# A change to a kernel

A Trainium2 kernel in Tile for eight cores. Each change is traced through the code before it is run; then its result is given, and at the end why.

## The inputs

From the reference program:

~~~python
kernel_name = 'mk_conv_seq_d1_conv_nchw256_40551f'
~~~

The reference program's inputs, by name, type and shape, before any split over the cores:

~~~text
x: bfloat16 [16, 256, 96, 96]
L0_conv_prototypes: bfloat16 [1, 16, 256]
L0_conv_pos_embed: bfloat16 [1, 256, 64, 64]
L0_conv_q_w: bfloat16 [256, 256]
L0_conv_q_b: bfloat16 [256]
L0_conv_k_w: bfloat16 [256, 256]
L0_conv_k_b: bfloat16 [256]
L0_conv_v_w: bfloat16 [256, 256]
L0_conv_v_b: bfloat16 [256]
L0_conv_out_w: bfloat16 [256, 256]
L0_conv_out_b: bfloat16 [256]
L0_conv_dw_w: bfloat16 [256, 1, 3, 3]
L0_conv_bn_g: bfloat16 [256]
L0_conv_bn_b: bfloat16 [256]
L0_conv_bn_mean: bfloat16 [256]
L0_conv_bn_var: bfloat16 [256]
L0_conv_gn_g: bfloat16 [256]
L0_conv_gn_b: bfloat16 [256]
~~~

## The kernel

This version passes the check below.

~~~python
import numpy as np
import ml_dtypes
import concourse.bass as bass
from concourse import mybir
from concourse.expressions_rust import smax, smin
from concourse.libnrt import PhysicalAddress
from concourse.replica_groups import get_dma_mask_from_physical, logical_to_physical_core_id
BF = mybir.dt.bfloat16
F32 = mybir.dt.float32
ACT = mybir.ActivationFunctionType
ALU = mybir.AluOpType
AX = mybir.AxisListType
ET = mybir.EngineType
NCORES = 8
B, C, H, W, P = 16, 256, 96, 96, 16
HW = H * W
AB = [1, 2, 3, 4, 5, 6, 7, 8, 0]
NA = len(AB)
SR = H // NCORES
SP_ = SR * W
NR = 16
UQ = HW // 2
DEPTH = 3
EPS = 1e-5
SCALE = C ** -0.5
def input_shard_spec():
    return {}
def _consts():
    ident = np.eye(128, dtype=np.float32)
    s0 = np.zeros((128, 98), np.float32)
    s1 = np.zeros((128, 98), np.float32)
    for w in range(96):
        s0[w, w + 1] = 1
        s1[w, w] = 1
    u6 = np.zeros((128, 96), np.float32)
    for w in range(96):
        k, r = divmod(w, 3)
        for j, v in {0: ((2 * k - 1, 1), (2 * k, 5)), 1: ((2 * k, 3), (2 * k + 1, 3)),
                     2: ((2 * k + 1, 5), (2 * k + 2, 1))}[r]:
            u6[min(max(j, 0), 63), w] += v
    e = np.zeros((128, 2, 256), np.float32)
    mo = np.zeros((128, 2), np.float32)
    for j in range(2):
        for r in range(4):
            dy = r - j
            for p in range(P):
                if 0 <= dy <= 2:
                    e[dy * 3 + 0, j, r * 16 + p] = 1
                    e[dy * 3 + 1, j, 64 + r * 16 + p] = 1
                    e[dy * 3 + 2, j, 128 + r * 16 + p] = 1
                if dy == 1:
                    mo[64 + r * 16 + p, j] = 1
    cb = np.concatenate([ident, s0, s1, u6, e.reshape(128, 512)], axis=1).astype(ml_dtypes.bfloat16)
    blk = np.kron(np.eye(4, dtype=np.float32), np.ones((32, 32), np.float32)) / (32.0 * HW)
    cf = np.concatenate([blk, mo], axis=1).astype(np.float32)
    m = np.ones((8, 14), np.float32)
    m[0, 0] = 0
    m[7, 13] = 0
    return cb, cf, m
def kernel(tc, ins, outs):
    nc = tc.nc
    out = outs[0]
    x = ins["x"]
    I = {k[len("L0_conv_"):]: v for k, v in ins.items() if k.startswith("L0_conv_")}
    cbn, cfn, mn = _consts()
    cb_d = nc.inline_tensor(cbn, name="cst_b")
    cf_d = nc.inline_tensor(cfn, name="cst_f")
    m_d = nc.inline_tensor(mn, name="cst_m")
    from contextlib import ExitStack
    with ExitStack() as es:
        sb = es.enter_context(tc.sbuf_pool(name="sb", bufs=1))
        wk = es.enter_context(tc.sbuf_pool(name="wk", bufs=2))
        pcv = es.enter_context(tc.psum_pool(name="pcv", bufs=2))
        py = es.enter_context(tc.psum_pool(name="py", bufs=2))
        pm = es.enter_context(tc.psum_pool(name="pm", bufs=2))
        slots = [sb.tile([128, HW], BF, name=f"slot{k}") for k in range(NR // 4)]
        xB = sb.tile([128, 2, HW], BF, name="xB")
        xA = [sb.tile([128, 2, 14, W], BF, name=f"xA{b}") for b in range(NA)]
        stx = [sb.tile([128, 16], F32, name=f"stx{b}") for b in range(NA)]
        rst = [sb.tile([128, 8, 16], F32, name=f"rst{b}") for b in range(NA)]
        PLA = sb.tile([96, 15, 16], BF, name="PLA")
        PLB = sb.tile([96, 8, SR * 16], BF, name="PLB")
        cb = sb.tile([128, cbn.shape[1]], BF, name="cb")
        cf = sb.tile([128, cfn.shape[1]], F32, name="cf")
        mA = sb.tile([96, 14], F32, name="mA")
        prot = sb.tile([16, C], BF, name="prot")
        imB = sb.tile([128, 48, 98], BF, name="imB")
        scratch, off = imB[:].rearrange("p a b -> p (a b)"), [0]
        def carve(*shape):
            n = int(np.prod(shape))
            v = scratch[:, off[0]:off[0] + n]
            off[0] += n + n % 2
            if len(shape) == 2:
                return v.rearrange("p (a b) -> p a b", b=shape[1])
            return v.rearrange("p (a b c) -> p a b c", b=shape[1], c=shape[2])
        kw, qw, vw, ow = carve(2, C), carve(2, C), carve(2, C), carve(2, C)
        posA = carve(2, 10, 64)
        Msb, owT = carve(2, C), carve(2, C)
        dwr = sb.tile([128, 2, 9], BF, name="dwr")
        obr = sb.tile([1, C], BF, name="obr")
        names = ["k_b", "q_b", "v_b", "bn_g", "bn_b", "bn_mean", "bn_var", "gn_g", "gn_b"]
        vc = sb.tile([128, len(names), 2], BF, name="vc")
        ident, S0, S1, U6 = cb[:, 0:128], cb[0:96, 128:226], cb[0:96, 226:324], cb[0:64, 324:420]
        E = [cb[0:9, 420 + 256 * j:676 + 256 * j] for j in range(2)]
        blk, mo = cf[:, 0:128], [cf[:, 128 + j:129 + j] for j in range(2)]
        xr = x.rearrange("b (h p) r w -> b p h r w", p=128)
        xrow = x.rearrange("b c r w -> (b c r) w")
        posr = I["pos_embed"].rearrange("o (h p) i j -> (o p) h i j", p=128)
        w2 = lambda n: I[n].rearrange("(h p) e -> p h e", p=128)
        v2 = lambda n: I[n].rearrange("(h p) -> p h", p=128)
        nc.sync.dma_start(out=kw, in_=w2("k_w"))
        nc.scalar.dma_start(out=qw, in_=w2("q_w"))
        nc.scalar.dma_start(out=cb[:], in_=cb_d[:, :])
        nc.scalar.dma_start(out=ow, in_=w2("out_w"))
        pida = nc.scalar.partition_id()
        nc.sync.dma_start(out=prot[:], in_=I["prototypes"][0])
        pid = nc.sync.partition_id()
        nc.sync.dma_start(out=posA[:, :, 1:9, :], in_=posr[:, :, bass.ds(pid * 8, 8), :])
        nc.scalar.dma_start(out=posA[:, :, 0:1, :], in_=posr[:, :, bass.ds(smax(pida * 8 - 1, 0), 1), :])
        nc.scalar.dma_start(out=posA[:, :, 9:10, :], in_=posr[:, :, bass.ds(smin(pida * 8 + 8, 63), 1), :])
        nc.scalar.dma_start(out=vw, in_=w2("v_w"))
        def load_strip(b):
            if AB[b]:
                src = xrow[bass.ds(pid * SR + (AB[b] * C * H - 1), C * H), :].rearrange("(h p r) w -> p h r w", p=128, r=H)
                nc.sync.dma_start(out=xA[b][:], in_=src[:, :, 0:14, :])
            else:
                top = smax(pid * SR - 1, 0)
                bot = smin(pid * SR + SR, H - 1)
                nc.sync.dma_start(out=xA[b][:, :, 1:13, :], in_=xr[0][:, :, bass.ds(pid * SR, SR), :])
                nc.sync.dma_start(out=xA[b][:, :, 0:1, :], in_=xr[0][:, :, bass.ds(top, 1), :])
                nc.sync.dma_start(out=xA[b][:, :, 13:14, :], in_=xr[0][:, :, bass.ds(bot, 1), :])
        load_strip(0)
        nc.sync.dma_start(out=mA[:], in_=m_d[bass.ds(pid, 1), :].broadcast_to([96, 14]))
        with nc.allow_non_contiguous_dma("vectors"):
            order = ["k_b", "q_b", "v_b", "out_b", "dw_w", "bn_var", "bn_g", "bn_mean", "bn_b", "gn_g", "gn_b"]
            for n in order:
                if n == "out_b":
                    nc.gpsimd.dma_start(out=obr[:], in_=I["out_b"].rearrange("(o c) -> o c", o=1))
                elif n == "dw_w":
                    nc.gpsimd.dma_start(out=dwr[:], in_=I["dw_w"].rearrange("(h p) o a b -> p h (o a b)", p=128))
                else:
                    nc.gpsimd.dma_start(out=vc[:, names.index(n), :], in_=v2(n))
        nc.sync.dma_start(out=cf[:], in_=cf_d[:, :])
        for b in range(1, NA):
            load_strip(b)
        mhalf = sb.tile([128, 2], F32, name="mhalf")
        nc.vector.memset(mhalf[:], -0.5)
        ENG = {ET.PE, ET.DVE, ET.Activation, ET.Pool}
        es.enter_context(tc.manual_schedule(engines=ENG))
        ones = sb.tile([1, 128], BF, name="ones")
        zw = sb.tile([128, 2, 384], BF, name="zw")
        e0 = sb.tile([1, 2], F32, name="e0")
        nc.vector.memset(zw[:], 0.0)
        nc.vector.memset(ones[:], 1.0)
        nc.vector.memset(e0[:], 0.0)
        for b in range(NA):
            nc.vector.memset(stx[b][:], 0.0)
        nc.scalar.activation(out=e0[:], in_=e0[:], func=ACT.Exp)
        warm = py.tile([128, 512], F32, name="yp")
        def busy(n):
            for k in range(n):
                nc.tensor.matmul(warm[:], lhsT=zw[:, 0, 0:128], rhs=zw[:].rearrange("p a b -> p (a b)")[:, 0:512], start=True, stop=True)
        kb_bc = sb.tile([128, 2, 16], BF, name="kb_bc")
        vb_bc = sb.tile([128, 2, 128], BF, name="vb_bc")
        protT = sb.tile([128, 2, 16], BF, name="protT")
        protR = sb.tile([128, 2, 8, 16], BF, name="protR")
        AT = sb.tile([128, 2, 16], BF, name="AT")
        Mq = sb.tile([128, 2], BF, name="Mq")
        a0 = sb.tile([1, 16], BF, name="a0")
        M2 = sb.tile([128, 2, C], BF, name="M2")
        vf = sb.tile([128, len(names), 2], F32, name="vf")
        inv = sb.tile([128, 2], F32, name="inv")
        beta = sb.tile([128, 2], F32, name="beta")
        dws = sb.tile([128, 2, 9], BF, name="dws")
        dwT = sb.tile([9, C], BF, name="dwT")
        VR = sb.tile([128, C], F32, name="VR")
        GA = sb.tile([64, 160], BF, name="GA")
        t6 = sb.tile([96, 5, 2, 16], F32, name="t6")
        t3 = sb.tile([96, 4, 16], F32, name="t3")
        busy(7)
        t = pm.tile([128, 2, 16], BF, name="pm")
        for h in range(2):
            nc.tensor.transpose(t[:, h, :], prot[:, h * 128:(h + 1) * 128], ident[0:16, 0:16])
        nc.vector.tensor_copy(out=protT[:], in_=t[:])
        nc.vector.tensor_copy(out=kb_bc[:], in_=vc[:, 0, :].unsqueeze(2).broadcast_to([128, 2, 16]))
        tM = pcv.tile([128, 2, 512], F32, name="cv")
        for h in range(2):
            for d in range(2):
                nc.tensor.matmul(tM[:, h, 0:C], lhsT=kw[:, d, h * 128:(h + 1) * 128], rhs=qw[:, d, :], start=d == 0, stop=d == 1)
        for h in range(2):
            nc.vector.tensor_copy(out=Msb[:, h, :], in_=tM[:, h, 0:C])
        to = pcv.tile([128, 4, 512], BF, name="cv")
        for d in range(2):
            for c in range(2):
                nc.tensor.transpose(to[:, 2 * d, c * 128:(c + 1) * 128], ow[:, c, d * 128:(d + 1) * 128], ident)
        nc.scalar.copy(out=owT, in_=to[:].rearrange("p (d z) q -> p d z q", z=2)[:, :, 0, 0:C])
        busy(3)
        ta = pm.tile([128, 2, 16], F32, name="pm")
        for h in range(2):
            for d in range(2):
                nc.tensor.matmul(ta[:, h, :], lhsT=qw[:, d, h * 128:(h + 1) * 128], rhs=kb_bc[:, d, :], start=not (h or d), stop=False)
        for h in range(2):
            for d in range(2):
                nc.tensor.matmul(ta[:, h, :], lhsT=Msb[:, d, h * 128:(h + 1) * 128], rhs=protT[:, d, :], start=False, stop=bool(h and d))
        nc.vector.tensor_scalar(out=AT[:], in0=ta[:], scalar1=SCALE, scalar2=None, op0=ALU.mult)
        tq = pm.tile([128, 2], F32, name="pm")
        for h in range(2):
            for d in range(2):
                nc.tensor.matmul(tq[:, h:h + 1], lhsT=kw[:, d, h * 128:(h + 1) * 128], rhs=vc[:, 1, d:d + 1], start=d == 0, stop=d == 1)
        nc.scalar.copy(out=Mq[:], in_=tq[:])
        t2 = pcv.tile([128, 2, 512], F32, name="cv")
        for h in range(2):
            for d in range(2):
                nc.tensor.matmul(t2[:, h, 0:C], lhsT=vw[:, d, h * 128:(h + 1) * 128], rhs=owT[:, d, :], start=d == 0, stop=d == 1)
        nc.scalar.copy(out=M2[:], in_=t2[:, :, 0:C])
        tg = pm.tile([64, 10, 16], F32, name="pm")
        for i in range(10):
            for h in range(2):
                nc.tensor.matmul(tg[:, i, :], lhsT=posA[:, h, i, :], rhs=AT[:, h, :], start=not (i or h), stop=False)
        ta = pm.tile([1, 16], F32, name="pm")
        for d in range(2):
            nc.tensor.matmul(ta[:], lhsT=vc[:, 1, d:d + 1], rhs=kb_bc[:, d, :], start=d == 0, stop=False)
        for d in range(2):
            nc.tensor.matmul(ta[:], lhsT=Mq[:, d:d + 1], rhs=protT[:, d, :], start=False, stop=d == 1)
        nc.vector.tensor_scalar(out=a0[:], in0=ta[:], scalar1=SCALE, scalar2=None, op0=ALU.mult)
        def logit_rows(lg, rows, first=False):
            for k, (i, b, r) in enumerate(rows):
                for h in range(2):
                    nc.tensor.matmul(lg[:, i, :], lhsT=xA[b][:, h, r, :], rhs=AT[:, h, :], start=first and not (k or h), stop=False)
        def add_position(lg, n):
            for k in range(n):
                nc.tensor.matmul(lg[:, 14 * k:14 * k + 14, :].rearrange("p r q -> p (r q)"), lhsT=ident[0:96, 0:96],
                                 rhs=PLA[:, 0:14, :].rearrange("p r q -> p (r q)"), start=False, stop=k == n - 1)
        nc.tensor.matmul(tg[:], lhsT=ones[:, 0:64], rhs=a0[:].unsqueeze(1).broadcast_to([1, 10, 16]), start=False, stop=True)
        nc.vector.tensor_copy(out=GA[:], in_=tg[:].rearrange("p i q -> p (i q)"))
        nc.vector.tensor_copy(out=vb_bc[:], in_=vc[:, 2, :].unsqueeze(2).broadcast_to([128, 2, 128]))
        nc.vector.tensor_copy(out=protR[:], in_=protT[:].unsqueeze(2).broadcast_to([128, 2, 8, 16]))
        lg0 = pm.tile([96, 14, 16], F32, name="pm")
        logit_rows(lg0, [(r, 0, r) for r in range(7)], True)
        t = pm.tile([96, 160], F32, name="pm")
        nc.tensor.matmul(t[:], lhsT=U6, rhs=GA[:], start=True, stop=True)
        logit_rows(lg0, [(r, 0, r) for r in range(7, 14)])
        nc.vector.tensor_scalar(out=t6[:].rearrange("p a b q -> p (a b q)"), in0=t[:], scalar1=1.0 / 36, scalar2=None, op0=ALU.mult)
        plv = PLA[:].rearrange("p (k r) q -> p k r q", r=3)
        nc.vector.tensor_scalar(out=t3[:], in0=t6[:, 1:5, 0, :], scalar1=3.0, scalar2=None, op0=ALU.mult)
        nc.vector.scalar_tensor_tensor(out=plv[:, :, 0, :], in0=t6[:, :, 0, :], scalar=5.0, in1=t6[:, :, 1, :], op0=ALU.mult, op1=ALU.add)
        nc.vector.scalar_tensor_tensor(out=plv[:, :, 1, :], in0=t6[:, :, 1, :], scalar=5.0, in1=t6[:, :, 0, :], op0=ALU.mult, op1=ALU.add)
        nc.vector.scalar_tensor_tensor(out=plv[:, 0:4, 2, :], in0=t6[:, 0:4, 1, :], scalar=3.0, in1=t3[:], op0=ALU.mult, op1=ALU.add)
        def soft1(lg, n, L=None, exp=True):
            L = wk.tile([96, 28, 16], F32, name="L") if L is None else L
            s = wk.tile([96, 28], F32, name="s")
            nc.vector.tensor_reduce(out=s[:, 0:n], in_=lg[:, 0:n], axis=AX.X, op=ALU.max)
            nc.vector.tensor_tensor(out=L[:, 0:n], in0=lg[:, 0:n], in1=s[:, 0:n].unsqueeze(2).broadcast_to([96, n, 16]), op=ALU.subtract)
            if exp:
                exp_(L, n)
            return L
        def exp_(L, n):
            nc.scalar.activation(out=L[:, 0:n], in_=L[:, 0:n], func=ACT.Exp)
        def soft2(L, n, attn_out, mask=None):
            r_ = wk.tile([96, 28], F32, name="rr")
            nc.vector.tensor_reduce(out=r_[:, 0:n], in_=L[:, 0:n], axis=AX.X, op=ALU.add)
            nc.vector.reciprocal(out=r_[:, 0:n], in_=r_[:, 0:n])
            if mask is not None:
                for k in range(0, n, 14):
                    nc.vector.tensor_tensor(out=r_[:, k:k + 14], in0=r_[:, k:k + 14], in1=mask, op=ALU.mult)
            nc.vector.tensor_tensor(out=attn_out, in0=L[:, 0:n], in1=r_[:, 0:n].unsqueeze(2).broadcast_to([96, n, 16]), op=ALU.mult)
        tv_ = pcv.tile([128, C], F32, name="cv")
        for d in range(2):
            nc.tensor.matmul(tv_[:], lhsT=protR[:, d].rearrange("p a q -> p (a q)"), rhs=M2[:, d, :], start=d == 0, stop=False)
        for d in range(2):
            nc.tensor.matmul(tv_[:], lhsT=vb_bc[:, d, :], rhs=owT[:, d, :], start=False, stop=False)
        nc.tensor.matmul(tv_[:], lhsT=ones[:], rhs=obr[:], start=False, stop=True)
        nc.scalar.copy(out=VR[:], in_=tv_[:])
        add_position(lg0, 1)
        nc.vector.tensor_copy(out=vf[:], in_=vc[:])
        nc.gpsimd.tensor_scalar(out=inv[:], in0=vf[:, 6, :], scalar1=EPS, scalar2=None, op0=ALU.add)
        nc.gpsimd.tensor_tensor(out=inv[:], in0=inv[:], in1=mhalf[:], op=ALU.pow)
        L0 = soft1(lg0, 14)
        lg1 = pm.tile([96, 14, 16], F32, name="pm")
        logit_rows(lg1, [(r, 1, r) for r in range(7)], True)
        nc.vector.tensor_tensor(out=inv[:], in0=inv[:], in1=vf[:, 3, :], op=ALU.mult)
        nc.vector.tensor_tensor(out=dws[:], in0=dwr[:], in1=inv[:].unsqueeze(2).broadcast_to([128, 2, 9]), op=ALU.mult)
        t = pcv.tile([9, 2, 128], BF, name="cv")
        for h in range(2):
            nc.tensor.transpose(t[:, h, :], dws[:, h, :], ident)
        nc.scalar.copy(out=dwT[:], in_=t[:].rearrange("p h q -> p (h q)"))
        logit_rows(lg1, [(r, 1, r) for r in range(7, 14)])
        add_position(lg1, 1)
        att0 = wk.tile([96, 28, 16], BF, name="attnA")
        soft2(L0, 14, att0[:, 0:14], mask=mA[:])
        L1 = soft1(lg1, 14)
        nc.scalar.activation(out=e0[:], in_=e0[:], func=ACT.Gelu)
        W1, W2, WO = [], [], []
        for j in range(2):
            t = pcv.tile([128, 2, 512], F32, name="cv")
            nc.tensor.matmul(t[:, 0, 0:C], lhsT=E[j][:, 0:128], rhs=dwT[:], start=True, stop=True)
            nc.tensor.matmul(t[:, 1, 0:C], lhsT=E[j][:, 128:256], rhs=dwT[:], start=True, stop=True)
            w12 = sb.tile([128, 2, C], BF, name=f"w12_{j}")
            wo = sb.tile([128, C], BF, name=f"wo_{j}")
            nc.vector.tensor_tensor(out=w12[:], in0=t[:, :, 0:C], in1=VR[:].unsqueeze(1).broadcast_to([128, 2, C]), op=ALU.mult)
            W1.append(w12[:, 0, :])
            W2.append(w12[:, 1, :])
            WO.append(wo)
        nc.vector.tensor_tensor(out=beta[:], in0=inv[:], in1=vf[:, 5, :], op=ALU.mult)
        nc.vector.tensor_tensor(out=beta[:], in0=vf[:, 4, :], in1=beta[:], op=ALU.subtract)
        nc.gpsimd.memset(xB[:].rearrange("p h f -> p (h f)").bitcast(F32), 0.0)
        def load_xB(q, after):
            bsrc = xr.rearrange("b p h r w -> b p h (r w)")[bass.ds(pid + (NA - 1), 1)]
            cs = slice(q * 24 * W, (q + 1) * 24 * W)
            ins = nc.sync.dma_start(out=xB[:, :, cs], in_=bsrc[:, :, :, cs].rearrange("o p h f -> (o p) h f"), cond=pid > 0)
            tc.add_manual_dep(ins.ins, after.ins.name, mybir.DependencyInfo(mybir.DependencyClass.Sync, mybir.DependencyReason.DATA),
                              reason="the sums go first")
        def keep_clock(t, n):
            for k in range(n):
                nc.tensor.matmul(t[:, k % 2, :], lhsT=zw[:, 0, 0:128], rhs=zw[:].rearrange("p a b -> p (a b)")[:, 0:512], start=True, stop=True)
        def im2col_pe(attn, g0, n2):
            t = pcv.tile([128, 2, 512], F32, name="cv")
            for k in range(2):
                for g in range(n2):
                    r = 2 * (g0 + k * n2 + g)
                    a = attn[:, r:r + 4, :].rearrange("p r q -> p (r q)")
                    nc.tensor.matmul(t[0:64, k, g * 98:(g + 1) * 98], lhsT=a, rhs=S0, start=True, stop=True)
                    nc.tensor.matmul(t[64:128, k, g * 98:(g + 1) * 98], lhsT=a, rhs=S1, start=True, stop=True)
            return t
        def im2col_copy(t, im, g0, n2):
            nc.scalar.copy(out=im[:, g0:g0 + 2 * n2, :].rearrange("p (k g) w -> p k (g w)", k=2), in_=t[:, :, 0:98 * n2])
        def im2col(attn, im, g0, n2):
            im2col_copy(im2col_pe(attn, g0, n2), im, g0, n2)
        def conv_pe(im, h, xv, g0, ng, between=None, fill=0):
            hs = slice(h * 128, (h + 1) * 128)
            n = ng * W
            cv = pcv.tile([128, 2, 512], F32, name="cv")
            keep_clock(cv, fill)
            i0, i2 = im[:, g0:g0 + ng, 0:96], im[:, g0:g0 + ng, 2:98]
            for j in range(2):
                nc.tensor.matmul(cv[:, j, 0:n], lhsT=W1[j][:, hs], rhs=i0, start=True, stop=False)
                nc.tensor.matmul(cv[:, j, 0:n], lhsT=W2[j][:, hs], rhs=i2, start=False, stop=True)
            if between:
                between()
            yp = []
            for j in range(2):
                yj = py.tile([128, 512], F32, name="yp")
                nc.tensor.matmul(yj[:, 0:n], lhsT=ident, rhs=xv[:, g0:g0 + ng, j, :], start=True, stop=False)
                nc.tensor.matmul(yj[:, 0:n], lhsT=WO[j][:, hs], rhs=i0, start=False, stop=True)
                yp.append(yj)
            return cv, yp, h, xv, g0, ng
        def gelu(c):
            cv, yp, h, xv, g0, ng = c
            g = wk.tile([128, 2, 384], BF, name="g")
            nc.scalar.activation(out=g[:, :, 0:ng * W], in_=cv[:, :, 0:ng * W], func=ACT.Gelu, bias=beta[:, h:h + 1])
            return g
        def conv_post(c, g, acc, hook=lambda: None):
            cv, yp, h, xv, g0, ng = c
            n = ng * W
            for j in range(2):
                last = nc.vector.scalar_tensor_tensor(
                    out=xv[:, g0:g0 + ng, j, :], in0=yp[j][:, 0:n].rearrange("p (g w) -> p g w", w=W), scalar=1.0,
                    in1=g[:, j, 0:n].rearrange("p (g w) -> p g w", w=W), op0=ALU.mult, op1=ALU.add, accum_out=acc[:, j:j + 1])
                hook()
            return last
        def affine(mean, msq, gamma, shift, sc, pool_pow):
            I32 = mybir.dt.int32
            m, v, a, b_ = (sc[:, k] for k in range(4))
            tt, ts, stt = nc.vector.tensor_tensor, nc.vector.tensor_scalar, nc.vector.scalar_tensor_tensor
            nc.vector.tensor_copy(out=m, in_=mean)
            yield
            tt(out=v, in0=m, in1=m, op=ALU.mult)
            yield
            stt(out=v, in0=msq, scalar=EPS, in1=v, op0=ALU.add, op1=ALU.subtract)
            yield
            if pool_pow:
                nc.gpsimd.tensor_scalar(out=v, in0=v, scalar1=EPS, scalar2=None, op0=ALU.max)
                nc.gpsimd.tensor_tensor(out=a, in0=v, in1=mhalf[:], op=ALU.pow)
                yield
            else:
                ts(out=v, in0=v, scalar1=EPS, scalar2=None, op0=ALU.max)
                yield
                ts(out=a.bitcast(I32), in0=v.bitcast(I32), scalar1=1, scalar2=None, op0=ALU.arith_shift_right)
                yield
                ts(out=a.bitcast(I32), in0=a.bitcast(I32), scalar1=-1.0, scalar2=float(0x5F3759DF), op0=ALU.mult, op1=ALU.add)
                yield
                for _ in range(2):
                    tt(out=b_, in0=a, in1=a, op=ALU.mult)
                    yield
                    stt(out=b_, in0=b_, scalar=-0.5, in1=v, op0=ALU.mult, op1=ALU.mult)
                    yield
                    stt(out=a, in0=b_, scalar=1.5, in1=a, op0=ALU.add, op1=ALU.mult)
                    yield
            tt(out=a, in0=a, in1=gamma, op=ALU.mult)
            yield
            tt(out=b_, in0=m, in1=a, op=ALU.mult)
            yield
            tt(out=b_, in0=shift, in1=b_, op=ALU.subtract)
            yield
        junk = sb.tile([128, SP_], BF, name="junk")
        yA = [xA[b][:, :, 1:13, :].rearrange("p h r w -> p h (r w)") for b in range(NA)]
        NSUB = NR // 2
        grp = [list(range(8))]
        nsem = 1 + 2 * NA + NR + 2 * NSUB
        with tc.collective(replica_groups=grp, shared_outs=[PLB[:], *(r[:] for r in rst), *(s[:] for s in slots)], sems=nsem) as cc:
            it = iter(cc.sems)
            take = lambda n: [next(it) for _ in range(n)]
            s_pl, = take(1)
            s_st, s_land, s_open = take(NA), take(NR), take(NA)
            s_sub, s_credit = take(NSUB), take(NSUB)
            inc = cc.remote_dma_broadcast_einops(PLB[:], PLA[:, 1:13, :].rearrange("p r q -> p (r q)"), remote_sem=s_pl,
                                                 repeat="R p f -> S p R f")
            cc.wait_inc(s_pl, inc, acquire=[PLB[:]])
            outr = out.rearrange("b (h p) r w -> b h p (r w)", p=128)
            def route(arm, to):
                src = arm.pa.phys % 128
                dst = logical_to_physical_core_id(arm.logical - arm.logical % 8 + to, arm.node_id_4)
                pa = PhysicalAddress.from_phys(dst, node_id=arm.node_id_4)
                m = get_dma_mask_from_physical(src, dst)
                assert m.bit_count() == (16 if (to or arm.logical) % 8 < 4 else 8), (arm, to)
                return dict(pid=pa.pnc, routing_id=pa.rid), m
            def new_im():
                return wk.tile([128, 6, 98], BF, name="imA")
            def columns(at):
                im = new_im()
                im2col(at, im, 0, 3)
                return im
            def finish(bs):
                nb = len(bs)
                tot = wk.tile([128, 8], F32, name="tot")
                for i, b in enumerate(bs):
                    nc.vector.tensor_reduce(out=tot[:, 4 * i:4 * i + 4], in_=rst[b][:].rearrange("p r (k q) -> p k r q", q=4),
                                            axis=AX.XY, op=ALU.add)
                    yield
                t = pm.tile([128, 512], F32, name="pm")
                nc.tensor.matmul(t[:, 0:4 * nb], lhsT=blk, rhs=tot[:, 0:4 * nb], start=True, stop=True)
                t = t[:, 0:4 * nb]
                yield True
                tv = t.rearrange("p (b h k) -> p b h k", h=2, k=2)
                sct = wk.tile([128, 4, 4], F32, name="sc")
                sc = sct[:, :, 0:2 * nb].rearrange("p k (b h) -> p k b h", h=2)
                bc = lambda v: v.unsqueeze(1).broadcast_to([128, nb, 2])
                yield from affine(tv[:, :, :, 0], tv[:, :, :, 1], bc(vf[:, 7, :]), bc(vf[:, 8, :]), sc, bs == [0])
                for i, b in enumerate(bs):
                    for h in range(2):
                        nc.vector.tensor_scalar(out=yA[b][:, h, :], in0=yA[b][:, h, :], scalar1=sct[:, 2, 2 * i + h:2 * i + h + 1],
                                                scalar2=sct[:, 3, 2 * i + h:2 * i + h + 1], op0=ALU.mult, op1=ALU.add)
                        yield
            def stats_send(b):
                inc = cc.remote_dma_broadcast_einops(rst[b][:], stx[b][:], remote_sem=s_st[b], repeat="R p f -> S p R f")
                cc.wait_inc(s_st[b], inc, acquire=[rst[b][:]])
            def incs(r):
                return 16 if r < 4 else 8
            def ring(v, n=1):
                k = v % NR
                return slots[k // 4][:, (k % 4) * 2 * SP_:(k % 4 + n) * 2 * SP_]
            def arm_strip(arm, b, stores):
                rank = arm.logical % 8
                unit = lambda r: 7 * b + r - 1
                o = outr[AB[b]].rearrange("h p f -> p h f")
                if rank:
                    to, m = route(arm, 0)
                    v = unit(rank)
                    if v >= NR:
                        cc.wait_inc(s_open[b], 1, block_collective=True)
                    for h in range(2):
                        cc.remote_dma(ring(v)[:, h * SP_:(h + 1) * SP_], yA[b][:, h, :], remote_sem=s_land[v % NR], dma_engine_mask=m, **to)
                    return
                for r in range(1, 8):
                    if unit(r) >= NR:
                        to, m = route(arm, r)
                        cc.remote_sem_update(s_open[b], dma_engine_mask=m & -m, release=[ring(unit(r))], **to)
                store(stores, o[:, :, 0:SP_], yA[b])
                for r in (1, 4, 5, 6, 7, 2, 3):
                    land = ring(unit(r))
                    cc.wait_inc(s_land[unit(r) % NR], 2 * incs(r), acquire=[land])
                    store(stores, o[:, :, r * SP_:(r + 1) * SP_], land.rearrange("p (h f) -> p h f", h=2))
            def store(stores, dst, src):
                ins = nc.sync.dma_start(out=dst, in_=src)
                if len(stores) >= DEPTH:
                    tc.add_manual_dep(ins.ins, stores[-DEPTH].ins.name,
                                      mybir.DependencyInfo(mybir.DependencyClass.Sync, mybir.DependencyReason.DATA),
                                      reason="few stores queued, so that a slot's release is not behind them")
                stores.append(ins)
            units = [(h, s, q) for h in range(2) for s in (1, 4, 2, 6, 3, 5, 7) for q in range(2)]
            def arm_units(arm, stores):
                rank = arm.logical % 8
                if rank:
                    to, m = route(arm, 0)
                for v, (h, s, q) in enumerate(units):
                    k = v % NSUB
                    land = ring(2 * v, 2)
                    if rank == s:
                        cc.wait_inc(s_credit[k], 1, block_collective=True)
                        cc.remote_dma(land, xB[:, h, q * UQ:(q + 1) * UQ], remote_sem=s_sub[k], dma_engine_mask=m, **to)
                    elif not rank:
                        to, m = route(arm, s)
                        cc.remote_sem_update(s_credit[k], dma_engine_mask=m & -m, release=[land], **to)
                        cc.wait_inc(s_sub[k], incs(s), acquire=[land])
                        store(stores, outr[s + (NA - 1), h][:, q * UQ:(q + 1) * UQ], land)
            def send_strip(b):
                for arm in tc.SwitchCoreId([ET.Pool, ET.SP]):
                    arm_strip(arm, b, [])
            ims = {0: columns(att0)}
            for j in range(2):
                nc.scalar.activation(out=WO[j][:], in_=VR[:], func=ACT.Copy, scale=mo[j])
            busy(2)
            at1 = wk.tile([96, 28, 16], BF, name="attnA")
            soft2(L1, 14, at1[:, 0:14], mask=mA[:])
            ats = {1: at1[:, 0:14]}
            running = []
            def hook(n=1):
                for _ in range(n):
                    step = next(running[0], running) if running else None
                    if step is running:
                        running.pop(0)
                    if step is True:
                        break
            def drain():
                while running:
                    hook()
            blks = [(h, q) for h in range(2) for q in range(2)]
            pairs = [(2,), (3, 4), (5, 6), (7, 8)]
            Ls = [scratch[0:96, 896 * g:896 * (g + 1)].bitcast(F32).rearrange("p (r q) -> p r q", q=16) for g in range(len(pairs))]
            logits_at = [[(0, 0), (0, 1), (0, 2)], [(0, 3), (1, 0), (1, 1), (1, 2), (1, 3)], [(2, 0), (2, 1), (2, 2), (2, 3), (3, 0), (3, 1), (3, 2)],
                         [(4, 0), (4, 1), (4, 2), (4, 3), (5, 0), (5, 1), (5, 2)]]
            exps = {(0, 3): [0], (2, 0): [1], (4, 0): [2], (6, 0): [3]}
            weigh = {(1, 1): 0, (2, 1): 1, (4, 1): 2, (6, 1): 3}
            subtract = {at_[-1]: g for g, at_ in enumerate(logits_at)}
            spread = {}
            for g, (bs, at_) in enumerate(zip(pairs, logits_at)):
                rows = [(14 * i + r, m, r) for i, m in enumerate(bs) for r in range(14)]
                n = len(rows)
                for i, key in enumerate(at_):
                    spread[key] = (g, rows[i * n // len(at_):(i + 1) * n // len(at_)], i == 0)
            lgs = {}
            def softmax_steps(key):
                if key in subtract:
                    g = subtract[key]
                    add_position(lgs[g], len(pairs[g]))
                    soft1(lgs[g], 14 * len(pairs[g]), Ls[g], exp=False)
                if key in exps:
                    for g in exps[key]:
                        exp_(Ls[g], 14 * len(pairs[g]))
                    nc.scalar.activation(out=e0[:], in_=e0[:], func=ACT.Gelu)
                if key in weigh:
                    g = weigh[key]
                    at = sb.tile([96, 28, 16], BF, name=f"attnP{g}")
                    soft2(Ls[g], 14 * len(pairs[g]), at[:, 0:14 * len(pairs[g])], mask=mA[:])
                    ats.update({m: at[:, 14 * i:14 * i + 14] for i, m in enumerate(pairs[g])})
            cols = {}
            def between(b, k):
                def run():
                    if (b, k) in spread:
                        g, rows, first = spread[b, k]
                        if first:
                            lgs[g] = pm.tile([96, 28, 16], F32, name="pm")
                        logit_rows(lgs[g], rows, first)
                    if k == 3 and b + 1 < NA:
                        cols[b + 1] = im2col_pe(ats[b + 1], 0, 3)
                return run
            xvs = [[xA[b][:, h, 1:13, :].rearrange("p (g j) w -> p g j w", j=2) for h in range(2)] for b in range(NA)]
            sts = [stx[b][:].rearrange("p (h k q) -> p h k q", h=2, k=2) for b in range(NA)]
            def square(b, k):
                h, q = blks[k]
                nc.scalar.activation(out=junk[:, 0:SP_ // 2], in_=yA[b][:, h, q * (SP_ // 2):(q + 1) * (SP_ // 2)], func=ACT.Square,
                                     accum_out=sts[b][:, h, 1, q:q + 1])
                if k == 3:
                    stats_send(b)
            def block(b, k):
                h, q = blks[k]
                return conv_pe(ims[b], h, xvs[b][h], 3 * q, 3, between(b, k), fill=1)
            begin = {(1, 1): 0, (2, 3): 1, (3, 2): 2} | {(b + 2, 0): b for b in range(3, 7)}
            send = {(3, 1): 1, (4, 2): 2} | {(b + 2, 3): b for b in range(3, 7)}
            seq = [(b, k) for b in range(NA) for k in range(4)]
            c = block(0, 0)
            for i, (b, k) in enumerate(seq):
                if (b, k) in begin:
                    running.append(finish([begin[b, k]]))
                if (b, k) in send:
                    drain()
                    send_strip(send[b, k])
                if (b, k) == (1, 1):
                    hook(2)
                g = gelu(c)
                nxt = block(*seq[i + 1]) if i + 1 < len(seq) else None
                h, q = blks[k]
                done = conv_post(c, g, sts[b][:, h, 0, 2 * q:2 * q + 2], lambda: hook(4 if (b, k) == (1, 1) else 5 if b == 2 or (b, k) == (3, 0) else 3))
                if (b, k) == (1, 1):
                    drain()
                    send_strip(0)
                if k == 0 and 2 <= b < 6:
                    load_xB(b - 2, done)
                c = nxt
                if i and i != 4:
                    square(*seq[i - 1])
                if i == 3:
                    square(b, k)
                if k == 2 and b + 1 < NA:
                    ims[b + 1] = new_im()
                    im2col_copy(cols[b + 1], ims[b + 1], 0, 3)
                softmax_steps((b, k))
            square(*seq[-1])
            drain()
            running.append(finish([NA - 2]))
            at = sb.tile([96, 98, 16], BF, name="attnB")
            nc.vector.memset(at[:, 0:1, :], 0.0)
            nc.vector.memset(at[:, 97:98, :], 0.0)
            pl = PLB[:].rearrange("p a (r q) -> p (a r) q", q=16)
            def logits_B(q):
                lg = pm.tile([96, 24, 16], F32, name="pm")
                for r in range(24):
                    for h in range(2):
                        nc.tensor.matmul(lg[:, r, :], lhsT=xB[:, h, (24 * q + r) * W:(24 * q + r + 1) * W], rhs=AT[:, h, :],
                                         start=not (r or h), stop=False)
                nc.tensor.matmul(lg[:].rearrange("p r q -> p (r q)"), lhsT=ident[0:96, 0:96],
                                 rhs=pl[:, 24 * q:24 * q + 24, :].rearrange("p r q -> p (r q)"), start=False, stop=True)
                return lg
            lgs = [logits_B(0), logits_B(1)]
            Ls = [soft1(lgs[0], 24)]
            for q in range(4):
                if q < 3:
                    Ls.append(soft1(lgs[q + 1], 24))
                if q < 2:
                    lgs.append(logits_B(q + 2))
                soft2(Ls[q], 24, at[:, 1 + 24 * q:25 + 24 * q, :])
            running.append(finish([NA - 1]))
            cols = lambda g: im2col(at, imB, 8 * g, 4)
            cols(0)
            for h in range(2):
                sums = wk.tile([128, 24], F32, name="sums")
                sq = wk.tile([128, 12], F32, name="sq")
                st2 = wk.tile([128, 2], F32, name="st2")
                xv = xB[:, h, :].rearrange("p (g j w) -> p g j w", j=2, w=W)
                def square(g):
                    nc.scalar.activation(out=junk[:, 0:8 * W], in_=xB[:, h, g * 8 * W:(g + 1) * 8 * W], func=ACT.Square,
                                         accum_out=sq[:, g:g + 1])
                c = conv_pe(imB, h, xv, 0, 4)
                for g in range(12):
                    if h == 0 and g % 2 == 1 and g < 11:
                        cols((g + 1) // 2)
                    nxt = conv_pe(imB, h, xv, 4 * g + 4, 4) if g < 11 else None
                    conv_post(c, gelu(c), sums[:, 2 * g:2 * g + 2], lambda: hook(3))
                    c = nxt
                    if g:
                        square(g - 1)
                square(11)
                nc.vector.tensor_reduce(out=st2[:, 0:1], in_=sums[:], axis=AX.X, op=ALU.add)
                nc.vector.tensor_reduce(out=st2[:, 1:2], in_=sq[:], axis=AX.X, op=ALU.add)
                t = pm.tile([128, 2], F32, name="pm")
                nc.tensor.matmul(t[:], lhsT=blk, rhs=st2[:], start=True, stop=True)
                sc = wk.tile([128, 4, 1], F32, name="scB")
                for _ in affine(t[:, 0:1], t[:, 1:2], vf[:, 7, h:h + 1], vf[:, 8, h:h + 1], sc, False):
                    pass
                for q in range(2):
                    cs = slice(q * UQ, (q + 1) * UQ)
                    nc.vector.tensor_scalar(out=xB[:, h, cs], in0=xB[:, h, cs], scalar1=sc[:, 2, 0:1], scalar2=sc[:, 3, 0:1],
                                            op0=ALU.mult, op1=ALU.add)
            for arm in tc.SwitchCoreId([ET.Pool, ET.SP]):
                stores = []
                for b in range(NA - 2, NA):
                    arm_strip(arm, b, stores)
                arm_units(arm, stores)
~~~

## The check

Each version is built for the chip and then run in the instruction-level simulator with its race detector on. The run must end, and the outputs must be finite and agree with the reference within bounds. A version can fail by a data race, a semaphore race, a deadlock, NaN or inf, wrong values, a read of memory that it has not written, or a refusal by the build. The simulator fills memory that was never written with NaN and refuses most reads of bytes that still belong to an earlier tile. Tile gives a tile its slot at its first write; tiles of one tag take their slots in the order in which the code first writes them, while other ready work may be reordered; a deadlock over slots is found when the kernel is built.

## Change 1, to the kernel above

~~~diff
--- before.py
+++ after.py
@@ -393,6 +393,7 @@
             tt(out=b_, in0=shift, in1=b_, op=ALU.subtract)
             yield
         junk = sb.tile([128, SP_], BF, name="junk")
+        junk2 = xA[1][:, 0, 0:8, :].rearrange("p r w -> p (r w)")
         yA = [xA[b][:, :, 1:13, :].rearrange("p h r w -> p h (r w)") for b in range(NA)]
         NSUB = NR // 2
         grp = [list(range(8))]
@@ -435,7 +436,7 @@
                 sct = wk.tile([128, 4, 4], F32, name="sc")
                 sc = sct[:, :, 0:2 * nb].rearrange("p k (b h) -> p k b h", h=2)
                 bc = lambda v: v.unsqueeze(1).broadcast_to([128, nb, 2])
-                yield from affine(tv[:, :, :, 0], tv[:, :, :, 1], bc(vf[:, 7, :]), bc(vf[:, 8, :]), sc, bs == [0])
+                yield from affine(tv[:, :, :, 0], tv[:, :, :, 1], bc(vf[:, 7, :]), bc(vf[:, 8, :]), sc, bs[0] < 3)
                 for i, b in enumerate(bs):
                     for h in range(2):
                         nc.vector.tensor_scalar(out=yA[b][:, h, :], in0=yA[b][:, h, :], scalar1=sct[:, 2, 2 * i + h:2 * i + h + 1],
@@ -544,6 +545,13 @@
                     soft2(Ls[g], 14 * len(pairs[g]), at[:, 0:14 * len(pairs[g])], mask=mA[:])
                     ats.update({m: at[:, 14 * i:14 * i + 14] for i, m in enumerate(pairs[g])})
             cols = {}
+            plB = PLB[:].rearrange("p a (r q) -> p (a r) q", q=16)
+            LB = [scratch[0:96, 1632 + 768 * q:2400 + 768 * q].bitcast(F32).rearrange("p (r q) -> p r q", q=16) for q in range(4)]
+            def logits_B(lg, q, r0, n):
+                for r in range(r0, r0 + n):
+                    for h in range(2):
+                        nc.tensor.matmul(lg[:, r, :], lhsT=xB[:, h, (24 * q + r) * W:(24 * q + r + 1) * W], rhs=AT[:, h, :],
+                                         start=not (r or h), stop=False)
             def between(b, k):
                 def run():
                     if (b, k) in spread:
@@ -551,6 +559,11 @@
                         if first:
                             lgs[g] = pm.tile([96, 28, 16], F32, name="pm")
                         logit_rows(lgs[g], rows, first)
+                    if b >= 6:
+                        i = 4 * (b - 6) + k
+                        if i % 3 == 0:
+                            lgs["B", i // 3] = pm.tile([96, 24, 16], F32, name="pm")
+                        logits_B(lgs["B", i // 3], i // 3, 8 * (i % 3), 8)
                     if k == 3 and b + 1 < NA:
                         cols[b + 1] = im2col_pe(ats[b + 1], 0, 3)
                 return run
@@ -565,8 +578,8 @@
             def block(b, k):
                 h, q = blks[k]
                 return conv_pe(ims[b], h, xvs[b][h], 3 * q, 3, between(b, k), fill=1)
-            begin = {(1, 1): 0, (2, 3): 1, (3, 2): 2} | {(b + 2, 0): b for b in range(3, 7)}
-            send = {(3, 1): 1, (4, 2): 2} | {(b + 2, 3): b for b in range(3, 7)}
+            begin = {(1, 1): 0, (2, 2): 1, (3, 2): 2} | {(b + 2, 0): b for b in range(3, 7)}
+            send = {(b + 2, 3): b for b in range(3, 7)}
             seq = [(b, k) for b in range(NA) for k in range(4)]
             c = block(0, 0)
             for i, (b, k) in enumerate(seq):
@@ -577,10 +590,15 @@
                     send_strip(send[b, k])
                 if (b, k) == (1, 1):
                     hook(2)
+                if i - 24 in (2, 5, 8, 11):
+                    q = (i - 24) // 3
+                    nc.tensor.matmul(lgs["B", q][:].rearrange("p r q -> p (r q)"), lhsT=ident[0:96, 0:96],
+                                     rhs=plB[:, 24 * q:24 * q + 24, :].rearrange("p r q -> p (r q)"), start=False, stop=True)
+                    soft1(lgs["B", q], 24, LB[q], exp=False)
                 g = gelu(c)
                 nxt = block(*seq[i + 1]) if i + 1 < len(seq) else None
                 h, q = blks[k]
-                done = conv_post(c, g, sts[b][:, h, 0, 2 * q:2 * q + 2], lambda: hook(4 if (b, k) == (1, 1) else 5 if b == 2 or (b, k) == (3, 0) else 3))
+                done = conv_post(c, g, sts[b][:, h, 0, 2 * q:2 * q + 2], lambda: hook(4 if b == 1 else 5 if b < 4 else 3))
                 if (b, k) == (1, 1):
                     drain()
                     send_strip(0)
@@ -594,6 +612,9 @@
                 if k == 2 and b + 1 < NA:
                     ims[b + 1] = new_im()
                     im2col_copy(cols[b + 1], ims[b + 1], 0, 3)
+                if k == 0 and b in (3, 4):
+                    drain()
+                    send_strip(b - 2)
                 softmax_steps((b, k))
             square(*seq[-1])
             drain()
@@ -601,44 +622,39 @@
             at = sb.tile([96, 98, 16], BF, name="attnB")
             nc.vector.memset(at[:, 0:1, :], 0.0)
             nc.vector.memset(at[:, 97:98, :], 0.0)
-            pl = PLB[:].rearrange("p a (r q) -> p (a r) q", q=16)
-            def logits_B(q):
-                lg = pm.tile([96, 24, 16], F32, name="pm")
-                for r in range(24):
-                    for h in range(2):
-                        nc.tensor.matmul(lg[:, r, :], lhsT=xB[:, h, (24 * q + r) * W:(24 * q + r + 1) * W], rhs=AT[:, h, :],
-                                         start=not (r or h), stop=False)
-                nc.tensor.matmul(lg[:].rearrange("p r q -> p (r q)"), lhsT=ident[0:96, 0:96],
-                                 rhs=pl[:, 24 * q:24 * q + 24, :].rearrange("p r q -> p (r q)"), start=False, stop=True)
-                return lg
-            lgs = [logits_B(0), logits_B(1)]
-            Ls = [soft1(lgs[0], 24)]
+            weigh_B = lambda q: soft2(LB[q], 24, at[:, 1 + 24 * q:25 + 24 * q, :])
             for q in range(4):
-                if q < 3:
-                    Ls.append(soft1(lgs[q + 1], 24))
-                if q < 2:
-                    lgs.append(logits_B(q + 2))
-                soft2(Ls[q], 24, at[:, 1 + 24 * q:25 + 24 * q, :])
+                exp_(LB[q], 24)
+            weigh_B(0)
+            weigh_B(1)
+            im2col(at, imB, 0, 4)
             running.append(finish([NA - 1]))
-            cols = lambda g: im2col(at, imB, 8 * g, 4)
-            cols(0)
             for h in range(2):
                 sums = wk.tile([128, 24], F32, name="sums")
                 sq = wk.tile([128, 12], F32, name="sq")
                 st2 = wk.tile([128, 2], F32, name="st2")
                 xv = xB[:, h, :].rearrange("p (g j w) -> p g j w", j=2, w=W)
                 def square(g):
-                    nc.scalar.activation(out=junk[:, 0:8 * W], in_=xB[:, h, g * 8 * W:(g + 1) * 8 * W], func=ACT.Square,
-                                         accum_out=sq[:, g:g + 1])
+                    y = xB[:, h, g * 8 * W:(g + 1) * 8 * W]
+                    if g % 2:
+                        nc.vector.scalar_tensor_tensor(out=junk2, in0=y, scalar=1.0, in1=y, op0=ALU.mult, op1=ALU.mult, accum_out=sq[:, g:g + 1])
+                    else:
+                        nc.scalar.activation(out=junk[:, 0:8 * W], in_=y, func=ACT.Square, accum_out=sq[:, g:g + 1])
                 c = conv_pe(imB, h, xv, 0, 4)
                 for g in range(12):
-                    if h == 0 and g % 2 == 1 and g < 11:
-                        cols((g + 1) // 2)
-                    nxt = conv_pe(imB, h, xv, 4 * g + 4, 4) if g < 11 else None
-                    conv_post(c, gelu(c), sums[:, 2 * g:2 * g + 2], lambda: hook(3))
+                    gl = gelu(c)
+                    due = h == 0 and g % 2 == 0 and g < 10
+                    held = []
+                    take_cols = lambda: held.append(im2col_pe(at, 4 * g + 8, 4))
+                    nxt = conv_pe(imB, h, xv, 4 * g + 4, 4, take_cols if due else None, fill=1) if g < 11 else None
+                    conv_post(c, gl, sums[:, 2 * g:2 * g + 2], lambda: hook(3))
                     c = nxt
                     if g:
                         square(g - 1)
+                    if due:
+                        im2col_copy(held[0], imB, 4 * g + 8, 4)
+                    if h == 0 and g in (0, 3):
+                        weigh_B(2 if g == 0 else 3)
                 square(11)
                 nc.vector.tensor_reduce(out=st2[:, 0:1], in_=sums[:], axis=AX.X, op=ALU.add)
                 nc.vector.tensor_reduce(out=st2[:, 1:2], in_=sq[:], axis=AX.X, op=ALU.add)
~~~

### Trace

1. The hunks, in order.
- `junk2` names `xA[1][:, 0, 0:8, :]`, 768 bf16 per partition. No tile is added.
- `finish` passes `bs[0] < 3`, so `affine` takes its Pool branch for samples 0, 1 and 2.
- `plB` views `PLB`. `LB[q]` views `scratch` (the bytes of `imB`) at 1632+768q, and `logits_B` becomes a piecewise helper.
- `between` gains B logits for b >= 6, in `pm` tiles.
- `begin` and `send`: `finish([1])` starts at (2,2). Strips 1 and 2 go at the end of (3,0) and (4,0).
- A position matmul and `soft1(..., exp=False)` run at i = 26, 29, 32, 35. Hook counts change.
- The tail: exps and weighing come from `LB`. Odd squares move to the Vector engine into `junk2`, the column matmuls move inside `conv_pe`, and `weigh_B(2)` and `weigh_B(3)` come late.

2. `pm` has two buffers; can a B tile starve it? `block(*seq[i + 1])` runs at trip i, so `between(6,0)` first writes B0 at trip 23. Its pieces are rows 0-7, 8-15 and 16-23, at trips 23, 24 and 25. Trip 26 issues the position matmul and `soft1`, both before `nxt = block(...)` writes B1.
- The group-3 logits end at `softmax_steps((5,2))`, trip 22. `finish([3])` is drained at trip 23 by `send` before the block.
- Order from there: B0 (23), t of finish 4 (24), B1 (26), t of finish 5 (28), B2 (29), B3 (32), t of finish 6 (32), then the tail's tiles.
- At trip 32 `soft1` of B2 precedes B3, and the t of finish 5 was drained at trip 31. At most two tiles live at once.
- The last trip, 35, takes B3 after `between(8,3)`, issued at trip 34. The matmul that PE waits behind is always earlier in PE order, so no cycle appears.

3. Are the B sums right? A tile is 24*16*4 = 1536 bytes, inside one 2 KiB bank. `start=not (r or h)` is true only for r = 0, h = 0. The Trainium skill's PSUM page says `first_mm` clears the bits of the whole bank in the written quadrants. Rows 8 and on therefore overwrite at h = 0 and add at h = 1. Convolution matmuls in between use other banks. `plB[:, 24 * q:...]` then adds with start=False. `PLB` was acquired by `cc.wait_inc(s_pl, ...)` before the loop.

4. Is `xB` there when B logits read it? `load_xB(b - 2, done)` is written at trips 8, 12, 16 and 20 and brings rows 24q to 24q+23. The first reads are at trips 23, 26, 29 and 32. The zero fill by `nc.gpsimd.memset` covers core 0. Each load stands in the code before the strip send that follows it. The readers come after the writers by data dependency, and `conv_post` changes `xB` only in the tail.

5. `LB` bytes: LB[0] 1632-2400, LB[1] 2400-3168, LB[2] 3168-3936, LB[3] 3936-4704; `scratch` has 48*98 = 4704 elements. `Ls[3]` lies at 2688-3584 and its last read is `weigh` at (6,1), trip 25. LB[0] is first written at trip 26, over the dead `Ls[1]` and `Ls[2]`. The carved weights end at 4352 and are last read in the setup. The start, 3264 bytes, is a multiple of four, so the fp32 view is aligned.

6. Does `imB` overwrite unread `LB`? Copies of eight groups cover 784 elements. Groups 0-7 end at 784 and groups 8-15 (g = 0) at 1568, both below 1632.
- g = 2 writes 1568-2352, in LB[0], weighed before the loop.
- g = 4 writes 2352-3136, in LB[0] and LB[1], both weighed.
- g = 6 writes 3136-3920, in LB[1] and LB[2]; `weigh_B(2)` was at g = 0.
- g = 8 writes 3920-4704, in LB[2] and LB[3]; `weigh_B(3)` was at g = 3.
Every overwrite follows its last read in code, so tracked dependencies order it.

7. Are `at` rows written before the columns read them? Columns at loop g read rows 2*(4g+8) through 17 more.
- g = 0 reads 16-33, with 1-48 ready.
- g = 2 reads 32-49; row 49 comes from `weigh_B(2)` at the end of g = 0.
- g = 4 reads 48-65.
- g = 6 reads 64-81; row 73 on comes from `weigh_B(3)` at g = 3.
- g = 8 reads 80-97, row 97 being the memset.
`conv_pe` at loop g needs groups 4g+4 to 4g+7: g = 1 needs 8-11, copied at the end of g = 0; g = 3 needs 16-19, copied at the end of g = 2. `due` ends at g = 8, which completes group 47.

8. `pcv` in the tail, two buffers: `gl = gelu(c)` now precedes `conv_pe`. At g = 0 the next `cv` takes the second slot, and the columns tile needs the slot that `gelu(c)` frees. That gelu is already ahead on ScalarE. At g = 1 the new `cv` takes the slot of the columns tile, which was freed by `im2col_copy`. The `yp` tiles wait for `conv_post(c)`, whose Vector work depends only on earlier PE work. `keep_clock` with fill=1 writes `cv` with start=True before the real start=True, so it is cleared again.

9. The hooks: could Vector wait for a PE matmul that stands behind `yp` tiles it must release? `finish` yields True after its matmul and `hook` breaks there. The next `affine` operation therefore follows another `scalar_tensor_tensor`. From j = 0, the j = 1 release comes before the wait; from j = 1, both releases have already been issued. Larger counts do not skip that break.

10. Pool branch for samples 1 and 2: `v` is [128,1,2] and `mhalf` [128,2], the shapes of sample 0, and all lie in SBUF. The PSUM operands stay on Vector: `tensor_copy(out=m, in_=mean)` and `msq`. The two Pool operations keep each partition on its own core. Statistics 1 are sent at trip 8 and used from trip 10; statistics 2 are sent at trip 12 and used from 14. `drain()` precedes each earlier `send_strip`. Strip 1 has units 7-13 and needs no credit; strip 2's credits come from strip 0's slots, freed without it.

11. `junk2` covers rows 1-7 of `yA[1]`, the source of strip 1's remote DMA or store. Is that read finished? Its issue alone would not show it. The read is named by `remote_dma(..., yA[b][:, h, :], ...)` or `store` far earlier, and the Vector write is a tracked write to the same tile, so a wait on the DMA's completion follows. How a remote DMA reports its source read is not printed. Conv reads of `xA[1]` ended long before.

12. Odd squares: `in0=y, in1=y`, mult by mult, 768 elements, and an fp32 `accum_out` column. Both inputs start at partition 0. Rows of g-1 are final after `conv_post(g-1)`. The sum is right if the accumulator adds whatever op1 is; `conv_post` uses op1 add, so the printed code does not settle it. The Trainium skill does not say.

13. Weighing: slots, banks, row coverage and overlaps all close by count. The riskiest new access is the Vector write to `junk2` over a remote DMA's source, closed by the tracked read in `cc.remote_dma(ring(v)..., yA[b][:, h, :]`. Second is the reduction of `accum_out` under op1 mult. The forecast is a pass.

Verdict before the run: it passes the check (chance of passing: 73 in 100).

### Result

The version passed the check.

## Why change 1 passed

A near version deadlocked:

~~~text
concourse.bass_interp.DeadlockException: Deadlock detected!
Tile pm_16170 (needed by I-16171, InstMatmult from kernel.py::432) is waiting for a slot of tag 'pm' (without tag= or offset=, a tile's tag is its name) of pool 'pm' (bufs=2); all of that tag's slots are held by pm_13258, pm_16144.
If the tiles on a line above must be live at the same time, raise bufs= for their tag or give some of them another tag.
Core 0, ins I-16174, InstTensorCopy from kernel.py::365 deadlocked waiting for instruction I-16171, InstMatmult from kernel.py::432 to complete in instruction I-16174
[cut]
~~~

From that version to this one:

~~~diff
--- before.py
+++ after.py
@@ -591,4 +591,9 @@
                 if (b, k) == (1, 1):
                     hook(2)
+                if i - 24 in (2, 5, 8, 11):
+                    q = (i - 24) // 3
+                    nc.tensor.matmul(lgs["B", q][:].rearrange("p r q -> p (r q)"), lhsT=ident[0:96, 0:96],
+                                     rhs=plB[:, 24 * q:24 * q + 24, :].rearrange("p r q -> p (r q)"), start=False, stop=True)
+                    soft1(lgs["B", q], 24, LB[q], exp=False)
                 g = gelu(c)
                 nxt = block(*seq[i + 1]) if i + 1 < len(seq) else None
@@ -612,9 +617,4 @@
                     send_strip(b - 2)
                 softmax_steps((b, k))
-                if i - 24 in (2, 5, 8, 11):
-                    q = (i - 24) // 3
-                    nc.tensor.matmul(lgs["B", q][:].rearrange("p r q -> p (r q)"), lhsT=ident[0:96, 0:96],
-                                     rhs=plB[:, 24 * q:24 * q + 24, :].rearrange("p r q -> p (r q)"), start=False, stop=True)
-                    soft1(lgs["B", q], 24, LB[q], exp=False)
             square(*seq[-1])
             drain()
~~~

The risky place is tag `pm`, with two buffers. Its users include the B logit tiles and the tile of `finish` for `lhsT=blk`.

At trip 32, (8,0), `finish([6])` begins and `block(*seq[i + 1])` first writes B3 through `between(8,1)`. B2 has held a slot since trip 29. In this version the `if i - 24 in (2, 5, 8, 11):` block stands before `nxt = block(...)`, so `soft1` reads B2 for the last time before B3 is written. `finish` then finds the other slot free.

The near version ran that block at the trip's end. B2 and B3 then held both slots when the hooks inside `conv_post` reached the matmul of `finish`. Its affine `tensor_copy(out=m, in_=mean)` waited for it. B2's position matmul stood behind the matmul on TensorE, and its `soft1` stood behind the copy on VectorE, so B2 could not be released.

The message fits: `pm_16170` is needed by InstMatmult I-16171, the slots are held by `pm_13258` and `pm_16144` (B2 and B3, since trip 32 is the only trip in which a B tile is first written in the block just before a `finish` matmul), and I-16174, an InstTensorCopy, waits for I-16171. Deciding rule: two slots per tag, first writes taken in code order, with TensorE and VectorE held to the written order by `manual_schedule`; the first and the last come from the code, the second from the check's text.

On a chip. No chip run of this version is shown, and a pass in the simulator leaves that open.

The trace in hindsight. Step 2 decided it: it recounts B0 23, B1 26, B2 29, B3 32, puts `soft1` of B2 before B3 at trip 32, and finds two live tiles at most. Those counts hold.

Step 11 is false in "covers rows 1-7 of `yA[1]`": those are rows 1 to 7 of `xA[1]`, which are rows 0 to 6 of `yA[1]`. Its conclusion is unaffected.

Step 11 rests on remote-DMA source tracking that is not printed, and step 12 left the accumulator under op1 mult open. The pass settles both for this simulator run only. Step 13 ranked these two above the `pm` slots, where the near version broke.

To carry over. When logit tiles that live across trips are added to a two-slot tag shared with another routine, list every first write and last read in code order and check that a tile's last read is issued before a third tile is first written, or that this read and the work before it on its engine depend only on PE work earlier than that write, as with the `yp` tiles here.
